# Four-layer graph attention and transformer network over sixteen 512-node graphs

A Trainium2 kernel in raw Bass, and a series of changes to it. Each change is traced through the code, then its result is given.

The kernel takes sixteen graphs in pairs and gives each pair eight visits: four layers, with the two graphs alternating. Every engine walks the same list of steps, `PROLOGUE` once and then `TURN` inside a loop of `PAIRS` trips, and performs its own part of each step. Sync moves inputs, outputs and the query and key stacks by DMA. The tensor engine fills eight PSUM banks, the scalar engine does the activations and part of the copies, the vector engine does normalization, masking and the other copies, and gpsimd helps with `rstd` and the `pc` steps. Order comes from semaphores: `Walk.at` turns an event and a step into a count, `Walk.chain` links dependent instructions of one engine, and DMAs count by 16 on `x_loaded`, `adj_loaded`, `stacked` and `out_stored`.

## The inputs

The reference program's inputs, by name, type and shape:

~~~text
x: float32 [16, 512, 256]
adj: int32 [16, 512, 512]
L0_gnn_w: float32 [256, 256]
L0_gnn_a1: float32 [256, 1]
L0_gnn_a2: float32 [256, 1]
L1_gnn_Wq: float32 [256, 256]
L1_gnn_Wk: float32 [256, 256]
L1_gnn_Wv: float32 [256, 256]
L1_gnn_Wo: float32 [256, 256]
L2_gnn_W: float32 [256, 256]
L2_gnn_a: float32 [8, 64]
L3_gnn_Wq: float32 [256, 256]
L3_gnn_Wk: float32 [256, 256]
L3_gnn_Wv: float32 [256, 256]
L3_gnn_Wg: float32 [256, 512]
L3_gnn_bg: float32 [256]
~~~

## The kernel

This version passes the check below. Parts that the changes do not touch are left out, as marked.

~~~python
from contextlib import ExitStack
import concourse.bass as bass
from concourse import mybir
F32 = mybir.dt.float32
F32R = mybir.dt.float32r
BF16 = mybir.dt.bfloat16
I32 = mybir.dt.int32
ALU = mybir.AluOpType
ACT = mybir.ActivationFunctionType
AX_X = mybir.AxisListType.X
P = 128
B, N, D = 16, 512, 256
H, DK = 8, 32
NT = N // P
DC = D // P
PAIRS = B // 2
EPS = 1e-5
MASKED = -1e30
BIG = 3.0e38
SCALE = float(DK) ** -0.5
SLOPE0, SLOPE2 = 0.1, 0.2
XW = DK + 1
VISITS = 8
LAG = 2
def layer(v):
    return (v % VISITS) // 2
def graph(v):
    return v % 2
def prepare(v):
    mask = [("mask", v)] if layer(v) == 0 else []
    norm = [("stats", v), ("norm", v), ("ht", v, 0), ("ht", v, 1)]
    if layer(v) == 0:
        return mask + norm + [("s2", v)] + [("v0", v, t) for t in range(NT)]
    if layer(v) == 2:
        return norm + [("rows", v), ("cols", v), ("vp", v, 0), ("vp", v, 1)]
    return norm + [("vp", v, 0), ("vp", v, 1), ("qk", v, 0, 0), ("qk", v, 0, 1)] \
        + ([("maskt", v, 0), ("maskt", v, 1)] if layer(v) == 1 else [])
# ... lines 38 to 65 left out
def finish(v):
    if layer(v) in (0, 2):
        return ([("z2", v)] if layer(v) == 2 else []) + [("elu", v)]
    last = [("pv", v, 3), ("rb", v, 1), ("no", v, 1)]
    if layer(v) == 1:
        return last + [("y", v, 0), ("y", v, 1)]
    return last + [("cn", v, 0), ("gate", v, 0), ("cn", v, 1), ("gate", v, 1)]
def merge(main, side, start, end):
    out, done = [], 0
    for n, step in enumerate(main):
        while done < len(side) and n >= start + (end - start) * done / len(side):
            out.append(side[done])
            done += 1
        out.append(step)
    return out + side[done:]
# ... lines 81 to 96 left out
PROLOGUE = prepare(0)
TURN = turn()
TIMELINE = PROLOGUE + TURN
EVENTS = {
# ... lines 101 to 117 left out
def mover(step):
    return "act" if step[2] % 8 in (1, 4, 6) else "dve"
def events_of(step):
    own = EVENTS[step[0]]
    if step[0] == "tr":
        own = own + ["probst_by_" + mover(step)]
    return own
AT, PER, AHEAD = {}, {}, {}
for where, steps in (("prologue", PROLOGUE), ("turn", TURN)):
    for step in steps:
        for event in events_of(step):
# ... lines 129 to 133 left out
CREDIT = dict(PER)
MISC = ("ht", "s2", "v0", "vp", "qk", "rows", "cols", "maskt", "ms", "rb", "y", "cn", "gate")
MISC_LAST = {"ht": "ht_ready", "s2": "s2_ready", "v0": "v_ready", "vp": "v_ready", "qk": "lo_ready",
             "rows": "rows_ready", "cols": "cols_ready", "maskt": "maskt_ready", "ms": "ms_ready",
             "rb": "rb_ready", "y": "x_ready", "cn": "cn_used", "gate": "tanh_ready"}
misc_turn = [s for s in TURN if s[0] in MISC]
misc_pro = [s for s in PROLOGUE if s[0] in MISC]
assert len(misc_turn) % 2 == 0
def build(nc, x_in, adj_in, w0, w0t, a12_in, wq1, wk1, wv1, wo1, w2, w2t, a_gat, wq3, wk3, wv3, wg3, bg, out):
    with ExitStack() as ctx:
        def sb(name, shape, dt=F32):
            return ctx.enter_context(nc.sbuf_tensor(name, shape, dt))
        def ps(name, shape, dt=F32):
            return ctx.enter_context(nc.psum_tensor(name, shape, dt))
        def sem(name):
            return ctx.enter_context(nc.semaphore(name))
# ... lines 150 to 169 left out
        lo = [sb(f"lo{i}", [P, N], F32R) for i in range(2)]
        stack = [[sb(f"stack_{'qk'[w]}{b}", [96, 4, N], F32R) for w in range(2)] for b in range(2)]
        moved = [sb(f"moved{i}", [P, N]) for i in range(4)]
        probs = [sb(f"probs{i}", [P, N]) for i in range(4)]
# ... lines 174 to 193 left out
        wg_s = sb("wg_s", [P, 4, D])
        wt_s = ez
        a12 = sb("a12", [P, DC, 2])
        adiag = sb("adiag", [P, DC, 40])
        wa = sb("wa", [P, DC, 40])
        bg_s = sb("bg_s", [1, D])
        ident = sb("ident", [P, P])
        ident_b = sb("ident_b", [P, P], BF16)
        ones = sb("ones", [1, P])
        pscore = [ps(f"pscore{i}", [P, N]) for i in range(2)]
        ptrans = [ps(f"ptrans{i}", [P, N]) for i in range(2)]
        pout = [ps(f"pout{i}", [P, N]) for i in range(2)]
        pmisc = [ps(f"pmisc{i}", [P, N]) for i in range(2)]
        pmisc_b = [p[:, :].bitcast(BF16) for p in pmisc]
        S = {e: sem("s_" + e) for e in sorted({e for s in TIMELINE for e in events_of(s)})}
        x_loaded = [sem(f"x_loaded{g}") for g in range(2)]
        adj_loaded = [sem(f"adj_loaded{i}") for i in range(2)]
        out_stored = [sem(f"out_stored{g}") for g in range(2)]
        stacked = [sem(f"stacked{b}") for b in range(2)]
        w_loaded = sem("w_loaded")
        credits = sem("credits")
        carried = sem("carried")
        setup_pool = sem("setup_pool")
        setup_pe = sem("setup_pe")
        setup_dve = sem("setup_dve")
        link_dve = sem("link_dve")
        link_act = sem("link_act")
        link_pool = sem("link_pool")
        class Walk:
            def __init__(self, eng, link=None):
                self.eng, self.link, self.linked, self.i, self.base = eng, link, 0, None, 0
            def at(self, event, step):
                here = TIMELINE_AT[self.place]
                n = AT[event, step] + 1
                if self.i is None:
                    return CREDIT[event] + n - PER[event] + AHEAD[event]
                if TURN_AT[step] > self.place - len(PROLOGUE):
                    n -= PER[event]
                return self.i * PER[event] + CREDIT[event] + AHEAD.get(event, 0) + n
            def wait(self, event, step, apart=False):
                value = self.at(event, step)
                (self.wait_apart if apart and self.i is not None else self.eng.wait_ge)(S[event], value)
            def wait_apart(self, semaphore, value):
                self.eng.wait_ge(semaphore, value)
                self.eng.sem_inc(carried, 1)
            def chain(self, instruction, apart=False):
                self.linked += 1
                instruction.then_inc(self.link, 1)
                turns = 0 if self.i is None else self.i * self.per
                (self.wait_apart if apart and self.i is not None else self.eng.wait_ge)(
                    self.link, turns + self.base + self.linked)
            def run(self, eng_loop, do, per=0):
                self.per = per
                for self.place, step in enumerate(PROLOGUE):
                    do(step)
                self.base, self.linked = self.linked, 0
                with eng_loop(0, PAIRS) as i:
                    self.i = i
                    for n, step in enumerate(TURN):
                        self.place = len(PROLOGUE) + n
                        do(step)
                assert self.linked == per, self.linked
        TURN_AT = {s: n for n, s in enumerate(TURN)}
        TIMELINE_AT = TIMELINE
        def misc_bank(w, step):
            seq = misc_pro if w.i is None else misc_turn
            n = seq.index(step)
            return n, n % 2
        def misc_free(w, step):
            n, bank = misc_bank(w, step)
            if w.i is None:
                if n >= 2:
                    w.wait(MISC_LAST[misc_pro[n - 2][0]], misc_pro[n - 2])
            else:
                last = misc_turn[n - 2]
                w.wait(MISC_LAST[last[0]], last)
                if n < 2:
                    w.wait(MISC_LAST[misc_pro[-1][0]], misc_pro[-1])
            return bank
# ... lines 273 to 275 left out
        sc_at = {s: n for n, s in enumerate(scs)}
        assert len(trs) % 4 == 0 and len(scs) % 4 == 0 and [s[1:] for s in trs] == [s[1:] for s in scs]
        moves = {s: "probst_by_" + mover(s) for s in trs}
        score_of = {s: ("sc" if layer(s[1]) in (1, 3) else "e",) + s[1:] for s in trs}
        def unpack(n):
            return n // 16, (n // 4) % 4, n % 4
        qks = [s for s in TURN if s[0] == "qk"]
        assert len(qks) % 2 == 0
        def adj_count(w, v, t):
            if w.i is None:
                return CREDIT_ADJ + t + 1
            return w.i * 2 * NT + CREDIT_ADJ + NT + (0 if graph(v) == 1 else NT) + t + 1
        CREDIT_ADJ = 2 * NT
        def last_scores(w, step):
            _, v, b, _ = step
            here = TURN_AT[step]
            mine = [s for s in scs if s[0] == "sc" and unpack(s[2])[0] == b]
            before = [s for s in mine if TURN_AT[s] < here]
            return before[-1] if before else mine[-1]
        def last_of(w, kind, step):
            mine = [s for s in TURN if s[0] == kind]
            before = [s for s in mine if TURN_AT[s] < TURN_AT[step]]
            return before[-1] if before else mine[-1]
        def stage_free(w, eng, step):
            n = qks.index(step)
            last = qks[n - 2]
            b = last[2]
            done = [s for s in qks if s[2] == b]
            count = 16 * 12 * (done.index(last) + 1)
            if w.i is None:
                return
            turns = w.i * (16 * 12 * len(done)) + 16
            if n - 2 < 0:
                return eng.wait_ge(stacked[b], turns)
            eng.wait_ge(stacked[b], turns + count)
        def move_probs_t(w, step, copy):
            _, v, n = step
            bank = tr_at[step] % 2
            w.wait("probst_made", step)
            if layer(v) == 0:
                if v == 0 and n < 2:
                    w.wait("out_made", ("pv", 7, 3))
                elif n >= 2:
                    w.wait("out_made", ("pv0", v, n - 2))
                else:
                    w.wait("out_made", ("pv0", 0, n + 2))
                dst = probs_t[1][:, n % 2, :, 0:P]
                src = ptrans[bank][:, :].rearrange("p (c q) -> p c q", c=NT)
                return copy(dst, src)
            b, t, head = unpack(n)
            buf = (n // 8) % 2
            if n % 8 < 2:
                if n // 8 >= 2:
                    w.wait("out_made", ("pv", v, n // 8 - 2))
                elif v % 2 == 1:
                    w.wait("out_made", ("pv", v - 1, n // 8 + 2))
                elif v == 2:
                    w.wait("out_made", ("pv0", 1, 3))
                else:
                    w.wait("pc_made", ("pc", v - 1, H - 1))
                    w.wait("out_made", ("pv", 3, 3))
            dst = probs_t[buf][:, head, :, (t % 2) * P:(t % 2 + 1) * P]
            return copy(dst, ptrans[bank][:, :].rearrange("p (c q) -> p c q", c=NT))
        block = ctx.enter_context(nc.Block())
        @block.sync
        def _(sp):
            for name, src in (("q1", wq1), ("k1", wk1), ("v1", wv1), ("o1", wo1), ("2", w2),
                              ("q3", wq3), ("k3", wk3), ("v3", wv3)):
                sp.dma_start(w_s[name][:, :, :], src.rearrange("(c p) n -> p c n", p=P)).then_inc(w_loaded, 16)
            sp.dma_start(w0_s[:, :, 0:D], w0.rearrange("(c p) n -> p c n", p=P)).then_inc(w_loaded, 16)
            sp.dma_start(wg_s[:, :, :], wg3.rearrange("(c p) n -> p c n", p=P)).then_inc(w_loaded, 16)
            sp.dma_start(wt_s[:, 0:2, :], w0t.rearrange("(c p) n -> p c n", p=P)).then_inc(w_loaded, 16)
            sp.dma_start(wt_s[:, 2:4, :], w2t.rearrange("(c p) n -> p c n", p=P)).then_inc(w_loaded, 16)
            sp.dma_start(a12[:, :, :], a12_in.rearrange("(c p) o -> p c o", p=P)).then_inc(w_loaded, 16)
            sp.dma_start(bg_s[:, :], bg.rearrange("(a n) -> a n", a=1)).then_inc(w_loaded, 16)
            sp.wait_ge(setup_pool, 1)
            for h in range(H):
                rows_h = slice(32 * (h % 4), 32 * (h % 4) + 32)
                sp.dma_start(adiag[rows_h, h // 4, h:h + 1],
                             a_gat[h, DK:2 * DK].rearrange("(p o) -> p o", o=1)).then_inc(w_loaded, 16)
                sp.dma_start(adiag[rows_h, h // 4, 32 + h:33 + h],
                             a_gat[h, 0:DK].rearrange("(p o) -> p o", o=1)).then_inc(w_loaded, 16)
            def load_x(index, g):
                sp.dma_start(x[g][:, :, :], x_in[index, :, :].rearrange("(t p) d -> p t d", p=P))\
                    .then_inc(x_loaded[g], 16)
            def do(step):
                kind, v = step[0], step[1]
                g = graph(v)
                if kind == "mask":
                    first = w.i is None
                    index = 0 if first else ((2 * w.i + 2) % B if g == 0 else 2 * w.i + 1)
                    for t in range(NT):
                        sp.wait_ge(S["adj_used"], adj_count(w, v, t - 2))
                        sp.dma_start(adj[t % 2][:, :], adj_in[index, t * P:(t + 1) * P, :])\
                            .then_inc(adj_loaded[t % 2], 16)
                if kind == "qk":
                    _, _, b, which = step
                    w.wait("hi_ready", step, apart=True)
                    w.wait("lo_ready", step, apart=True)
                    if not (w.i is None):
                        w.wait("scores_made", last_scores(w, step))
                    n = qks.index(step) % 2
                    parts = (hi, hi, lo) if which == 0 else (hi, lo, hi)
                    for r, src in enumerate(parts):
                        for head in range(4):
                            sp.dma_start(stack[b][which][32 * r:32 * r + 32, head, :].bitcast(F32),
                                         src[n][32 * head:32 * head + 32, :].bitcast(F32)).then_inc(stacked[b], 16)
                if kind == "gate" and step[2] == 1:
                    w.wait("y_ready", step)
                    where = 2 * w.i + g
                    sp.dma_start(out[where, :, :].rearrange("(t p) d -> p t d", p=P), hn[g][:, :, :])\
                        .then_inc(out_stored[g], 16)
                    load_x((2 * w.i + 2 + g) % B, g)
            load_x(0, 0)
            load_x(1, 1)
            sp.wait_ge(credits, 1)
            w = Walk(sp)
            w.run(sp.Fori, do)
            for g in range(2):
                sp.wait_ge(out_stored[g], 16 * (PAIRS + 1))
                sp.wait_ge(x_loaded[g], 16 * (PAIRS + 1))
        @block.gpsimd
        def _(pool):
            gp = nc.gpsimd
            for e in S:
                start = CREDIT_ADJ if e == "adj_used" else CREDIT[e]
                pool.sem_inc(S[e], start)
            for s in stacked + out_stored:
                pool.sem_inc(s, 16)
            pool.sem_inc(credits, 1)
            gp.memset(adiag[:, :, :], 0.0).then_inc(setup_pool, 1)
            gp.memset(ident[:, :], 0.0)
            gp.memset(ident_b[:, :], 0.0)
            gp.memset(power[:, :], -0.5)
            gp.memset(ones[:, :], 1.0).then_inc(setup_pool, 1)
            pool.wait_ge(setup_pool, 2)
            gp.affine_select(out=ident[:, :], in_=ident[:, :], compare_op=ALU.not_equal, fill=1.0,
                             base=0, pattern=[[-1, P]], channel_multiplier=1).then_inc(setup_pool, 1)
            gp.affine_select(out=ident_b[:, :], in_=ident_b[:, :], compare_op=ALU.not_equal, fill=1.0,
                             base=0, pattern=[[-1, P]], channel_multiplier=1).then_inc(setup_pool, 1)
            w = Walk(pool, link_pool)
            def do(step):
                kind, v = step[0], step[1]
                g = graph(v)
                if kind == "stats":
                    w.wait("stats_ready", step, apart=True)
                    w.chain(gp.tensor_scalar(vare[:, :], mv[:, :, 1], EPS, None, op0=ALU.add))
                    gp.tensor_tensor(rstd[:, :], vare[:, :], power[:, :], ALU.pow)\
                        .then_inc(S["rstd_ready"], 1)
                if kind == "pc":
                    h = step[2]
                    w.wait("pc_ready", step)
                    w.wait("head_ready", last_of(w, "pc", step))
                    w.wait("ms_ready", ("ms", v, NT - 1))
                    src = part[h % 2]
                    def col(t):
                        return t[g][:, :, h:h + 1].broadcast_to([P, NT, XW])
                    w.chain(gp.tensor_tensor(diff[:, :, :], msum[:, :, h, :], src[:, :, XW:2 * XW], ALU.subtract))
                    w.chain(gp.tensor_tensor(diff[:, :, :], diff[:, :, :], col(eb), ALU.mult))
                    w.chain(gp.tensor_tensor(numer[:, :, h, :], src[:, :, 0:XW], col(ea), ALU.mult))
                    gp.tensor_tensor(numer[:, :, h, :], numer[:, :, h, :], diff[:, :, :], ALU.add)\
                        .then_inc(S["head_ready"], 1)
            w.run(pool.Fori, do, per=sum({"stats": 1, "pc": 3}.get(s[0], 0) for s in TURN))
        @block.scalar
        def _(act):
# ... lines 441 to 443 left out
            def do(step):
# ... lines 445 to 457 left out
                if kind == "vp":
                    j = step[2]
                    w.wait("v_made", step)
                    sc.activation(val[g][:, 2 * j:2 * j + 2, 0:D],
                                  pmisc[bank][:, :].rearrange("p (t d) -> p t d", t=2), ACT.Copy)\
                        .then_inc(S["v_ready"], 1)
                if kind == "qk":
                    w.wait("qk_made", step)
                    n = qks.index(step) % 2
                    stage_free(w, act, step)
                    sc.activation(hi[n][:, :], pmisc[bank][:, :], ACT.Copy).then_inc(S["hi_ready"], 1)
# ... lines 469 to 502 left out
                if kind == "sc":
                    n = sc_at[step]
                    b, t, head = unpack(step[2])
                    w.wait("scores_moved", step)
                    probs_free(w, n)
                    sc.activation(probs[n % 4][:, :], moved[n % 4][:, :], ACT.Exp, scale=-1.0,
                                  bias=shift[:, step[2]:step[2] + 1],
                                  accum_out=sums[g][:, b, t, head:head + 1]).then_inc(S["probs_ready"], 1)
                if kind == "tr" and mover(step) == "act":
                    move_probs_t(w, step, lambda o, i: sc.activation(o, i, ACT.Copy))\
                        .then_inc(S["probst_by_act"], 1)
                if kind == "rb":
                    w.wait("rb_made", step)
                    sc.activation(rb[:, :], pmisc[bank][:, :], ACT.Copy).then_inc(S["rb_ready"], 1)
                if kind == "elu":
                    w.wait("elu_min", step)
                    sc.activation(ez[:, :, :], ez[:, :, :], ACT.Exp).then_inc(S["elu_exp"], 1)
                if kind == "gate":
                    w.wait("gate_made", step)
                    w.wait("y_ready", last_of(w, "gate", step))
                    w.wait("x_ready", ("elu", 5))
                    sc.activation(tanh, pmisc[bank][:, :].rearrange("p (t d) -> p t d", t=2),
                                  ACT.Tanh, scale=0.5).then_inc(S["tanh_ready"], 1)
            def probs_free(w, n):
                w.wait("probst_made", trs[n - 4])
            w.run(act.Fori, do, per=sum({"cols": 2}.get(s[0], 0) for s in TURN))
        LINKS = {"stats": 1, "emax": 2, "e": 1, "rows": 2, "elu": 1, "gate": 1, "z2": 2, "pv0": 1, "rb": 1}
        @block.vector
        def _(dve):
            vec = nc.vector
            w = Walk(dve, link_dve)
            dve.wait_ge(credits, 1)
            dve.wait_ge(setup_pe, 1)
            vec.tensor_copy(w0_s[:, :, D], pmisc[0][:, 0:4].rearrange("p (c a) -> p c a", c=DC)[:, :, 0])\
                .then_inc(setup_dve, 1)
# ... lines 538 to 542 left out
            def do(step):
                kind, v = step[0], step[1]
                g = graph(v)
                L = layer(v)
                bank = misc_bank(w, step)[1] if kind in MISC else None
                turns = 0 if w.i is None else w.i
                if kind == "mask":
                    for t in range(NT):
                        first = w.i is None
                        seen = (t // 2 + 1) if first else turns * 4 + 2 + (0 if g == 1 else 2) + t // 2 + 1
                        dve.wait_ge(adj_loaded[t % 2], 16 * seen)
                        ins = vec.tensor_scalar(mask[g][:, t, :], adj[t % 2][:, :], 0.0, MASKED,
                                                op0=ALU.is_equal, op1=ALU.mult)
                        ins.then_inc(S["adj_used"], 1)
                    w.eng.wait_ge(S["adj_used"], adj_count(w, v, NT - 1))
                    vec.memset(small[:, 15:16], 0.0).then_inc(S["mask_ready"], 1)
                if kind == "maskt":
                    j = step[2]
                    w.wait("maskt_sums", step)
                    vec.tensor_scalar(edge_t[g][:, 2 * j:2 * j + 2, :],
                                      pmisc_b[bank].rearrange("p (t n) -> p t n", t=2),
                                      0.0, None, op0=ALU.is_equal).then_inc(S["maskt_ready"], 1)
                if kind == "stats":
                    if L == 0:
                        dve.wait_ge(x_loaded[g], 16 if w.i is None else (w.i + (2 if g == 0 else 1)) * 16)
                    else:
                        w.wait("x_ready", ("y", v - 2, 1) if L == 2 else ("elu", v - 2))
                    w.wait("rstd_ready", last_of(w, "stats", step)) if w.i is not None else None
                    w.wait("normed", last_of(w, "norm", step)) if w.i is not None else None
                    for t in range(NT):
                        ins = vec.bn_stats(bn[:, t, :], x[g][:, t, :])
                    w.chain(ins, apart=True)
                    for t in range(NT):
                        ins = vec.bn_aggr(mv[:, t, :], bn[:, t, :])
                    ins.then_inc(S["stats_ready"], 1)
                if kind == "norm":
                    w.wait("rstd_ready", ("stats", v))
                    if L == 0:
                        if w.i is not None:
                            dve.wait_ge(out_stored[g], 16 * (w.i + (2 if g == 0 else 1)))
                    for t in range(NT):
                        ins = vec.tensor_scalar(hn[g][:, t, :], x[g][:, t, :], mv[:, t, 0:1], rstd[:, t:t + 1],
                                                op0=ALU.subtract, op1=ALU.mult)
                    ins.then_inc(S["normed"], 1)
                if kind == "qk":
                    n = qks.index(step) % 2
                    stage_free(w, dve, step)
                    w.wait("hi_ready", step)
                    vec.tensor_tensor(lo[n][:, :], pmisc[bank][:, :], hi[n][:, :].bitcast(F32), ALU.subtract)\
                        .then_inc(S["lo_ready"], 1)
                if kind == "rows":
                    w.wait("rows_made", step)
                    pr = pmisc[bank]
                    vec.tensor_reduce(small[0:8, 12:13], pr[0:8, :], axis=AX_X, op=ALU.max)
                    w.chain(vec.tensor_reduce(small[32:40, 12:13], pr[0:8, :], axis=AX_X, op=ALU.max))
                    w.chain(vec.tensor_scalar(rows[g][0:8, :], pr[0:8, :], small[0:8, 12:13], None,
                                              op0=ALU.subtract))
                    vec.tensor_scalar(rows[g][32:40, :], pr[32:40, :], small[32:40, 12:13], None,
# ... lines 601 to 625 left out
                if kind == "sc":
                    n = sc_at[step]
                    b, t, head = unpack(step[2])
                    if step[2] == 0:
                        w.wait("mask_ready", ("mask", g))
                    w.wait("probs_ready", scs[n - 4])
                    w.wait("scores_made", step, apart=True)
                    vec.tensor_tensor_reduce(out=moved[n % 4][:, :], in0=pscore[n % 2][:, :],
# ... lines 634 to 636 left out
                        .then_inc(S["scores_moved"], 1)
                if kind == "tr" and mover(step) == "dve":
                    move_probs_t(w, step, vec.tensor_copy).then_inc(S["probst_by_dve"], 1)
                if kind == "rb":
# ... lines 641 to 658 left out
                if kind == "y":
# ... lines 660 to 662 left out
                    vec.tensor_tensor(half, pmisc[bank][:, :].rearrange("p (t d) -> p t d", t=2), half, ALU.add)\
                        .then_inc(S["x_ready"], 1)
                if kind == "pv0":
                    t = step[2]
# ... lines 667 to 702 left out
                if kind == "z2":
                    w.wait("head_ready", ("pc", v, H - 1))
                    den = ez[:, 0, 0:NT * H].rearrange("p (t h) -> p t h", t=NT)
                    w.wait("elu_exp", last_of(w, "elu", ("elu", v)))
                    w.wait("x_ready", ("elu", v - 1) if v == 5 else ("elu", 1))
                    w.chain(vec.tensor_scalar(den, numer[:, :, :, DK], 1e-37, None, op0=ALU.max))
                    w.chain(vec.reciprocal(den, den))
# ... lines 710 to 714 left out
                if kind == "elu":
# ... lines 716 to 721 left out
                    vec.scalar_tensor_tensor(out=x[g][:, :, :], in0=z[:, :, :], scalar=0.0,
                                             in1=x[g][:, :, :], op0=ALU.max, op1=ALU.add)\
                        .then_inc(S["x_ready"], 1)
                if kind == "cn":
                    j = step[2]
# ... lines 727 to 732 left out
                if kind == "gate":
# ... lines 734 to 739 left out
                    vec.scalar_tensor_tensor(out=hn[g][:, sl, :], in0=hn[g][:, sl, :], scalar=0.5,
                                             in1=x[g][:, sl, :], op0=ALU.mult, op1=ALU.add)\
                        .then_inc(S["y_ready"], 1)
            w.run(dve.Fori, do, per=sum(LINKS.get(s[0], 0) for s in TURN))
        @block.tensor
        def _(pe):
            mm = nc.tensor.matmul
            w = Walk(pe)
            pe.wait_ge(w_loaded, 16 * (14 + 2 * H))
            pe.wait_ge(credits, 1)
            for c in range(DC):
                for o in range(DC):
# ... lines 752 to 757 left out
            last.then_inc(setup_pe, 1)
            pe.wait_ge(setup_dve, 4)
            pe.wait_ge(setup_pool, 4)
            def do(step):
                kind, v = step[0], step[1]
                g = graph(v)
                L = layer(v)
                bank = misc_free(w, step) if kind in MISC else None
                if kind == "ht":
# ... lines 767 to 771 left out
                    last.then_inc(S["ht_made"], 1)
                if kind in ("s2", "v0", "vp", "rows", "qk"):
                    w.wait("ht_ready", ("ht", v, 1))
                if kind == "s2":
# ... lines 776 to 784 left out
                if kind == "vp":
# ... lines 786 to 791 left out
                    last.then_inc(S["v_made"], 1)
                if kind == "qk":
                    _, _, b, which = step
                    wp = w_s["qk"[which] + str(L)]
                    for c in range(DC):
                        last = mm(pmisc[bank][:, :], wp[:, c, P * b:P * b + P], ht[g][:, c, :],
# ... lines 798 to 804 left out
                    w.wait("rows_ready", ("rows", v), apart=True)
                    for t in range(NT):
                        last = nc.tensor.transpose(pmisc[bank][:, 40 * t:40 * t + 40],
                                                   rows[g][0:40, P * t:P * t + P], ident[0:40, 0:40])
                    last.then_inc(S["cols_made"], 1)
                if kind == "maskt":
                    j = step[2]
                    w.wait("mask_ready", ("mask", g))
                    for k in range(2):
                        for t in range(NT):
                            key = 2 * j + k
                            last = nc.tensor.transpose(pmisc_b[bank][:, N * k + P * t:N * k + P * t + P],
                                                       mask[g][:, t, P * key:P * key + P], ident_b[:, :])
                    last.then_inc(S["maskt_sums"], 1)
                if kind == "sc":
                    n = sc_at[step]
                    b, t, head = unpack(step[2])
                    if step[2] % 16 == 0:
                        blocks = [s for s in qks if s[2] == b]
                        seen = blocks.index(("qk", v, b, 1)) + 1
                        pe.wait_ge(stacked[b], w.i * (16 * 12 * len(blocks)) + 16 * 12 * seen + 16)
                    if step[2] >= 2:
                        w.wait("scores_moved", ("sc", v, step[2] - 2))
                    elif v % 2 == 1:
                        w.wait("scores_moved", ("sc", v - 1, 30 + step[2]))
                    else:
                        w.wait("scores_moved", ("sc", {2: 7, 6: 3}[v], 30 + step[2]))
                        w.wait("edges_ready", ("bc", 5, 6 + step[2]))
                    mm(pscore[n % 2][:, :], stack[b][0][:, head, P * t:P * t + P], stack[b][1][:, head, :],
                       start=True, stop=True).then_inc(S["scores_made"], 1)
                if kind == "tr":
                    at = tr_at[step]
                    w.wait("probs_ready", score_of[step])
                    last_tr = trs[at - 2]
                    w.wait(moves[last_tr], last_tr)
                    w.wait("pc_ready", ("pc", 5, H - 2 + at % 2))
                    for c in range(NT):
                        last = nc.tensor.transpose(ptrans[at % 2][:, P * c:P * c + P],
                                                   probs[sc_at[score_of[step]] % 4][:, P * c:P * c + P],
                                                   ident[:, :])
                    last.then_inc(S["probst_made"], 1)
                if kind == "pv0":
# ... lines 847 to 850 left out
                    if t >= 2:
                        w.wait("z_ready", ("pv0", v, t - 2))
                    elif v == 1:
                        w.wait("z_ready", ("pv0", 0, t + 2))
                    for c in range(NT):
# ... lines 856 to 858 left out
                if kind == "pv":
                    quarter = step[2]
                    b, half = quarter // 2, quarter % 2
                    mine = [s for s in trs if s[1] == v and s[2] // 8 == quarter]
                    for last in {moves[s]: s for s in mine}.values():
                        w.wait(moves[last], last)
# ... lines 865 to 871 left out
                    for c in range(NT):
                        for head in range(4):
                            col = DK * (4 * b + head)
                            last = mm(pout[b][32 * head:32 * head + 32, 2 * P * half:2 * P * (half + 1)],
                                      val[g][:, c, col:col + DK], probs_t[quarter % 2][:, head, c, :],
                                      start=c == 0, stop=c == NT - 1, skip_group_check=True)
                    last.then_inc(S["out_made"], 1)
# ... lines 879 to 901 left out
                if kind == "gate":
                    w.wait("ot_ready", ("no", v, 1))
                    for k in range(2):
# ... lines 905 to 907 left out
                        for c in range(4):
                            src = ot[:, c, P * t:P * t + P] if c < 2 else ht[g][:, c - 2, P * t:P * t + P]
                            last = mm(dst, src, wg_s[:, c, :], start=False, stop=c == 3)
                    last.then_inc(S["gate_made"], 1)
                if kind == "ms":
# ... lines 913 to 947 left out
def kernel(**inputs):
# ... lines 949 to 962 left out
    args = [nc.dram_tensor("in_" + n, a.shape, mybir.dt.from_np(a.dtype), kind="ExternalInput").ap()
            for n, a in arrays.items()]
    result = nc.dram_tensor("result", (B, N, D), F32, kind="ExternalOutput").ap()
# ... lines 966 to 969 left out
~~~

## The check

Each version is built for the chip and then run in the instruction-level simulator with its race detector on. The run must end, and the outputs must be finite and agree with the reference within bounds. A version can fail by a data race (a PSUM bank conflict among them), a semaphore race, a deadlock, NaN or inf, wrong values, a read of memory that it has not written, or a refusal by the build. The simulator fills memory that was never written with NaN and refuses most reads of bytes that still belong to an earlier tile.

## Change 1, to the kernel above

~~~diff
--- before.py
+++ after.py
@@ -304,9 +304,9 @@
             count = 16 * 12 * (done.index(last) + 1)
             if w.i is None:
                 return
-            turns = w.i * (16 * 12 * len(done)) + 16
+            turns = w.i * (16 * 12 * len(done))
             if n - 2 < 0:
-                return eng.wait_ge(stacked[b], turns)
+                return eng.wait_ge(stacked[b], turns + 0)
             eng.wait_ge(stacked[b], turns + count)
         def move_probs_t(w, step, copy):
             _, v, n = step
@@ -392,7 +392,7 @@
             w = Walk(sp)
             w.run(sp.Fori, do)
             for g in range(2):
-                sp.wait_ge(out_stored[g], 16 * (PAIRS + 1))
+                sp.wait_ge(out_stored[g], 16 * PAIRS)
                 sp.wait_ge(x_loaded[g], 16 * (PAIRS + 1))
         @block.gpsimd
         def _(pool):
@@ -400,8 +400,6 @@
             for e in S:
                 start = CREDIT_ADJ if e == "adj_used" else CREDIT[e]
                 pool.sem_inc(S[e], start)
-            for s in stacked + out_stored:
-                pool.sem_inc(s, 16)
             pool.sem_inc(credits, 1)
             gp.memset(adiag[:, :, :], 0.0).then_inc(setup_pool, 1)
             gp.memset(ident[:, :], 0.0)
@@ -579,7 +577,7 @@
                     w.wait("rstd_ready", ("stats", v))
                     if L == 0:
                         if w.i is not None:
-                            dve.wait_ge(out_stored[g], 16 * (w.i + (2 if g == 0 else 1)))
+                            dve.wait_ge(out_stored[g], 16 * (w.i + (1 if g == 0 else 0)))
                     for t in range(NT):
                         ins = vec.tensor_scalar(hn[g][:, t, :], x[g][:, t, :], mv[:, t, 0:1], rstd[:, t:t + 1],
                                                 op0=ALU.subtract, op1=ALU.mult)
@@ -822,7 +820,8 @@
                     if step[2] % 16 == 0:
                         blocks = [s for s in qks if s[2] == b]
                         seen = blocks.index(("qk", v, b, 1)) + 1
-                        pe.wait_ge(stacked[b], w.i * (16 * 12 * len(blocks)) + 16 * 12 * seen + 16)
+                        ahead = sum(1 for s in PROLOGUE if s[0] == "qk")
+                        pe.wait_ge(stacked[b], w.i * (16 * 12 * len(blocks)) + 16 * 12 * seen)
                     if step[2] >= 2:
                         w.wait("scores_moved", ("sc", v, step[2] - 2))
                     elif v % 2 == 1:
~~~

The change removes the starting increment of 16 on `stacked` and `out_stored` and lowers the waits on them by 16. Two things are to be checked: whether every wait on these semaphores, in `stage_free`, `norm`, `sc` and the closing loop, still counts exactly the transfers it needs, and whether the waits that become zero in the first turn guard buffers that no earlier transfer uses.

A `qk` step issues 3 × 4 = 12 transfers, 192 on `stacked[b]`, which now holds exactly 16 per landed transfer. The `sc` wait asks for all transfers of block `b` through `("qk", v, b, 1)`. SP starts no later transfer into that block before `scores_made` of `last_scores`, so no other increment stands in. In `stage_free` start and threshold both fall by 16, so `turns + count` still needs every 192 through `qks[n - 2]`. `out_stored[g]` gains 16 per turn. In turn i the `norm` of graph 0 prepares the next pair and needs i + 1 stores, `w.i + 1`; graph 1 needs i. The closing loop needs eight stores, `16 * PAIRS`.

The zero waits occur in turn 0. `prepare(0)` is layer 0 and has no `qk`, so for `n` 0 and 1 no transfer has yet read `hi` or `lo`. The `norm` of graph 1 in turn 0 comes before the first store of `hn[1]`, which follows the `gate` of visit 7. The new name `ahead` is never used.

Verdict: it passes the check.

Result: the version passed the check.

## Change 2, to the kernel above

~~~diff
--- before.py
+++ after.py
@@ -209,7 +209,7 @@
         x_loaded = [sem(f"x_loaded{g}") for g in range(2)]
         adj_loaded = [sem(f"adj_loaded{i}") for i in range(2)]
         out_stored = [sem(f"out_stored{g}") for g in range(2)]
-        stacked = [sem(f"stacked{b}") for b in range(2)]
+        stacked = [[sem(f"stacked_{'qk'[w]}{b}") for w in range(2)] for b in range(2)]
         w_loaded = sem("w_loaded")
         credits = sem("credits")
         carried = sem("carried")
@@ -299,15 +299,15 @@
         def stage_free(w, eng, step):
             n = qks.index(step)
             last = qks[n - 2]
-            b = last[2]
-            done = [s for s in qks if s[2] == b]
+            _, _, b, which = last
+            done = [s for s in qks if s[2:] == (b, which)]
             count = 16 * 12 * (done.index(last) + 1)
             if w.i is None:
                 return
             turns = w.i * (16 * 12 * len(done)) + 16
             if n - 2 < 0:
-                return eng.wait_ge(stacked[b], turns)
-            eng.wait_ge(stacked[b], turns + count)
+                return eng.wait_ge(stacked[b][which], turns)
+            eng.wait_ge(stacked[b][which], turns + count)
         def move_probs_t(w, step, copy):
             _, v, n = step
             bank = tr_at[step] % 2
@@ -379,7 +379,7 @@
                     for r, src in enumerate(parts):
                         for head in range(4):
                             sp.dma_start(stack[b][which][32 * r:32 * r + 32, head, :].bitcast(F32),
-                                         src[n][32 * head:32 * head + 32, :].bitcast(F32)).then_inc(stacked[b], 16)
+                                         src[n][32 * head:32 * head + 32, :].bitcast(F32)).then_inc(stacked[b][which], 16)
                 if kind == "gate" and step[2] == 1:
                     w.wait("y_ready", step)
                     where = 2 * w.i + g
@@ -400,7 +400,7 @@
             for e in S:
                 start = CREDIT_ADJ if e == "adj_used" else CREDIT[e]
                 pool.sem_inc(S[e], start)
-            for s in stacked + out_stored:
+            for s in stacked[0] + stacked[1] + out_stored:
                 pool.sem_inc(s, 16)
             pool.sem_inc(credits, 1)
             gp.memset(adiag[:, :, :], 0.0).then_inc(setup_pool, 1)
@@ -820,9 +820,10 @@
                     n = sc_at[step]
                     b, t, head = unpack(step[2])
                     if step[2] % 16 == 0:
-                        blocks = [s for s in qks if s[2] == b]
-                        seen = blocks.index(("qk", v, b, 1)) + 1
-                        pe.wait_ge(stacked[b], w.i * (16 * 12 * len(blocks)) + 16 * 12 * seen + 16)
+                        for which in range(2):
+                            same = [s for s in qks if s[2:] == (b, which)]
+                            seen = same.index(("qk", v, b, which)) + 1
+                            pe.wait_ge(stacked[b][which], w.i * (16 * 12 * len(same)) + 16 * 12 * seen + 16)
                     if step[2] >= 2:
                         w.wait("scores_moved", ("sc", v, step[2] - 2))
                     elif v % 2 == 1:
~~~

The change splits each `stacked[b]` into two semaphores, one for the query stack and one for the key stack, and makes each wait use its own count. Two things are to be checked: whether `stage_free` waits for all twelve transfers that read `hi[n]` and `lo[n]` two `qk` steps earlier, and whether the two waits in `sc` cover every transfer into both stacks of block `b`.

`last = qks[n - 2]` now selects both the block and the stack. Each of the four semaphores starts at 16 and gains 12 × 16 = 192 per `qk` step of its pair. `done` lists only steps of that pair, so `turns + count` is 16 plus every 192 through `last`. SP issues the pair's next step only after `scores_made` of `last_scores`, and before that score matmul the tensor engine has waited, at the block's first score, for both stacks of the block. No later transfer can fill in for an earlier one, so all twelve have read `hi` and `lo`. For `n - 2 < 0`, `turns` covers every transfer of the pair in earlier turns. In turn 0 it equals the start of 16, and nothing has read the buffers.

In `sc` the loop waits once per `which`. The SP transfer into `stack[b][which]` increments `stacked[b][which]`, and `same.index(("qk", v, b, which)) + 1` counts through this visit's step. The two waits stand for 12 transfers each, 24 together, which is everything written into both stacks of block `b`.

Verdict: it passes the check.

Result: the version passed the check.

## Change 3, to the kernel above

~~~diff
--- before.py
+++ after.py
@@ -822,7 +822,8 @@
                     if step[2] % 16 == 0:
                         blocks = [s for s in qks if s[2] == b]
                         seen = blocks.index(("qk", v, b, 1)) + 1
-                        pe.wait_ge(stacked[b], w.i * (16 * 12 * len(blocks)) + 16 * 12 * seen + 16)
+                        ahead = sum(1 for s in PROLOGUE if s[0] == "qk")
+                        pe.wait_ge(stacked[b], w.i * (16 * 12 * len(blocks)) + 16 * 12 * seen)
                     if step[2] >= 2:
                         w.wait("scores_moved", ("sc", v, step[2] - 2))
                     elif v % 2 == 1:
~~~

The change lowers the tensor engine's wait on `stacked[b]` before a block's first score matmul by 16 and adds an unused count, `ahead`. Two things are to be checked: whether the threshold, with the 16 that gpsimd adds at the start, implies that all transfers into `stack[b]` have landed, and whether any other wait before that matmul orders the last of those transfers.

Gpsimd adds 16 to each `stacked[b]` before the first transfer. A `qk` step adds 12 × 16 = 192. For visit 2, block 0, turn 0, `seen` is 2, so the wait asks for 0 + 384. The 24 transfers of `("qk", 2, 0, 0)` and `("qk", 2, 0, 1)` raise the semaphore from 16 to 400. Any 23 of them reach 384, so the wait can pass with one transfer into `stack[0]` still in flight, and the count does not tell which.

The step's remaining waits before that matmul are those for `step[2]` below 2 in an even visit: `scores_moved` of `("sc", 7, 30)` and `edges_ready` of `("bc", 5, 6)`. Both steps belong to later visits, so `Walk.at` resolves them to the previous turn, and in turn 0 to the starting credit. Neither follows a transfer of visit 2. The matmul reads `stack[b][0]` and `stack[b][1]` with nothing else ordering the last transfer, so several sets of increments can release the wait on `stacked[0]`.

Verdict: it fails with a semaphore race.

Result: the version failed with a semaphore race.

~~~text
SemaphoreRace: PE (I-4839) waits for semaphore $157 stacked0 >= 384, which can be met by SP (I-150) (incremented it to 32), SP (I-151) (incremented it to 48), SP (I-152) (incremented it to 64), SP (I-153) (incremented it to 80), SP (I-154) (incremented it to 96), SP (I-155) (incremented it to 112), SP (I-156) (incremented it to 128), SP (I-157) (incremented it to 144), SP (I-158) (incremented it to 160), SP (I-159) (incremented it to 176), SP (I-160) (incremented it to 192), SP (I-161) (incremented it to 208), SP (I-169) (incremented it to 224), SP (I-170) (incremented it to 240), SP (I-171) (incremented it to 256), SP (I-172) (incremented it to 272), SP (I-173) (incremented it to 288), SP (I-174) (incremented it to 304), SP (I-175) (incremented it to 320), SP (I-176) (incremented it to 336), SP (I-177) (incremented it to 352), SP (I-178) (incremented it to 368), SP (I-179) (incremented it to 384) and also by SP (I-151) (incremented it to 48), SP (I-152) (incremented it to 64), SP (I-153) (incremented it to 80), SP (I-154) (incremented it to 96), SP (I-155) (incremented it to 112), SP (I-156) (incremented it to 128), SP (I-157) (incremented it to 144), SP (I-158) (incremented it to 160), SP (I-159) (incremented it to 176), SP (I-160) (incremented it to 192), SP (I-161) (increment [cut]
~~~

## Change 4, on top of change 1

~~~diff
--- before.py
+++ after.py
@@ -313,11 +313,11 @@
             bank = tr_at[step] % 2
             w.wait("probst_made", step)
             if layer(v) == 0:
-                if v == 0 and n < 2:
+                if n == 0:
                     w.wait("out_made", ("pv", 7, 3))
-                elif n >= 2:
+                if n >= 2:
                     w.wait("out_made", ("pv0", v, n - 2))
-                else:
+                elif v == 1:
                     w.wait("out_made", ("pv0", 0, n + 2))
                 dst = probs_t[1][:, n % 2, :, 0:P]
                 src = ptrans[bank][:, :].rearrange("p (c q) -> p c q", c=NT)
~~~

The change rearranges the layer 0 waits on `out_made` in `move_probs_t`, so that `n == 0` waits for `("pv", 7, 3)` in both visits and `n == 1` of visit 0 has no such wait. Two things are to be checked: whether `n == 1` of visit 0 writes `probs_t[1]` only after its earlier readers finish, and whether visit 1 still waits for the right `pv0` steps.

The step `n == 1` of visit 0 writes `probs_t[1][:, 1, :, 0:P]`. `mover` gives it to the scalar engine, since 1 is in `(1, 4, 6)`, so the vector engine's wait at `n == 0` does not by itself cover it. The last earlier readers of `probs_t[1]` are the matmuls of `("pv", 7, 3)` in the previous turn. The scalar engine still waits for `probst_made` of its own `tr` step. Every engine walks the same `TURN`, so the tensor engine issued those `pv` matmuls before these transposes. The Trainium skill's page "TensorE: Matmul & The Clock Gate" states that matmuls complete in program order and that a transpose is a matmul. `probst_made` therefore implies that the `pv` reads are finished. In turn 0 there is no earlier reader.

In visit 1 the `elif v == 1` belongs to `if n >= 2`. Steps 0 and 1 wait for `("pv0", 0, 2)` and `("pv0", 0, 3)`, and later steps wait for `("pv0", v, n - 2)`, the same steps as in the version it starts from. The added wait at `n == 0` names a previous turn's count, which an earlier place already requires, so it blocks nothing.

Verdict: it passes the check.

Result: the version passed the check.
